# A change to a kernel

A Trainium2 kernel in Tile. Each change is traced through the code before it is run; then its result is given, and at the end why.

## The inputs

From the reference program:

~~~python
kernel_name = 'mk_sandwich_d2_jaxref_r8_d8c273'
~~~

The reference program's inputs, by name, type and shape:

~~~text
L0_attn_x: float32 [4, 1024, 128]
L0_attn_time_decay: float32 [128]
L0_attn_time_first: float32 [128]
L0_attn_time_shift: float32 [1, 1, 128]
L0_attn_Wk: float32 [128, 128]
L0_attn_Wv: float32 [128, 128]
L0_attn_Wr: float32 [128, 128]
L0_attn_Wck: float32 [512, 128]
L0_attn_Wcv: float32 [128, 512]
L0_attn_Wcr: float32 [128, 128]
L0_attn_ln1_w: float32 [128]
L0_attn_ln1_b: float32 [128]
L0_attn_ln2_w: float32 [128]
L0_attn_ln2_b: float32 [128]
L0_ffn_w_gate: float32 [16, 128]
L0_ffn_w1_e: float32 [16, 64, 128]
L0_ffn_w3_e: float32 [16, 64, 128]
L0_ffn_w2_e: float32 [16, 128, 64]
L0_ffn_w1_s: float32 [128, 128]
L0_ffn_w3_s: float32 [128, 128]
L0_ffn_w2_s: float32 [128, 128]
L1_attn_Wq: float32 [128, 128]
L1_attn_Wk: float32 [128, 128]
L1_attn_Wv: float32 [128, 128]
L1_attn_Wbeta: float32 [128, 32]
L1_attn_bbeta: float32 [32]
L1_attn_Wo: float32 [128, 128]
L1_attn_bo: float32 [128]
L1_attn_ln_gamma: float32 [128]
L1_attn_ln_beta: float32 [128]
L1_ffn_attn_norm_w: float32 [128]
L1_ffn_ffn_norm_w: float32 [128]
L1_ffn_wq: float32 [128, 128]
L1_ffn_wk: float32 [32, 128]
L1_ffn_wv: float32 [32, 128]
L1_ffn_wo: float32 [128, 128]
L1_ffn_gate_w: float32 [8, 128]
L1_ffn_expert_w: float32 [8, 128, 128]
~~~

## The kernel

This version passes the check below. Parts that the changes do not touch are left out, as marked.

~~~python
from collections import deque
from contextlib import ExitStack
import numpy as np
import concourse.bass as bass
import concourse.tile as tile
from concourse import mybir
from concourse.masks import make_causal_mask, make_identity
from concourse._compat import with_exitstack
FP = mybir.dt.float32
BF = mybir.dt.bfloat16
AF = mybir.ActivationFunctionType
ALU = mybir.AluOpType
AX = mybir.AxisListType
PSUM = bass.MemoryType.PSUM
P = 128
NB = 4
T = 1024
CH = 512
NH = T // CH
NBLK = T // P
MASKED = -1.0e30
VECS = [
    "time_first", "time_shift", "ln1_w", "ln1_b", "ln2_w", "ln2_b", "bo", "ln_gamma",
    "ln_beta", "attn_norm_w", "ffn_norm_w", "bbeta0", "bbeta1",
]
VI = {n: i for i, n in enumerate(VECS)}
def r3(ap, a):
    return ap.rearrange("p (a b) -> p a b", a=a)
@with_exitstack
def sandwich(ctx: ExitStack, tc: tile.TileContext, x, vecs, cmats, rope, wa, wb, wc, wd, out):
    nc = tc.nc
    const = ctx.enter_context(tc.tile_pool(name="const", bufs=1))
    dram = ctx.enter_context(tc.tile_pool(name="dram", bufs=2, space=bass.MemoryType.DRAM))
    for_a = ExitStack()
    pa = for_a.enter_context(tc.tile_pool(name="pa", bufs=1, side="left"))
    pb = ctx.enter_context(tc.tile_pool(name="pb", bufs=1, side="right"))
    nc.scalar.preload_act_table_set("natural_log_exp_and_others")
    cm = const.tile([P, 3 * P + 64], FP, name="cm")
    nc.sync.dma_start(out=cm, in_=cmats)
    center, mean, selden = (cm[:, i * P : (i + 1) * P] for i in range(3))
    into = r3(cm[:, 3 * P :], 2)
    vt = const.tile([P, len(VECS)], FP, name="vt")
    nc.sync.dma_start(out=vt, in_=vecs)
    def vec(name):
        i = VI[name]
        return vt[:, i : i + 1]
    xT = [const.tile([P, T], FP, name=f"xT{b}") for b in range(NB)]
    means = const.tile([P, NB, NBLK], FP, name="means")
    xtok = {}
    def load_x(b, h):
        xt = pa.tile([P, 4, P], FP, tag="xtok", name="xtok", bufs=2)
        nc.sync.dma_start(out=xt, in_=x[b, h * CH : (h + 1) * CH, :].rearrange("(n p) c -> p n c", p=P))
        xtok[b, h] = xt
    load_x(0, 0)
    wat = pa.tile([P, 12, P], FP, name="wat", bufs=1)
    nc.sync.dma_start(out=wat, in_=wa.rearrange("p (a b) -> p a b", a=12))
    load_x(0, 1)
    wbt = pb.tile([P, 3 * 1024 + 3 * 128 + 16], FP, name="wbt")
    nc.sync.dma_start(out=wbt, in_=wb)
    wct = const.tile([P, 4 * P + 32], FP, name="wct", bufs=1)
    nc.sync.dma_start(out=wct, in_=wc)
    ident = const.tile([P, P], FP, name="ident")
    make_identity(nc, ident)
    def filled(val, name):
        t = const.tile([P, 1], FP, name=name)
        nc.gpsimd.memset(t, val)
        return t
    one = filled(1.0, "one")
    eps5 = filled(1e-5, "eps5")
    eps6 = filled(1e-6, "eps6")
    eps10 = filled(1e-10, "eps10")
    eps11 = filled(1e-11, "eps11")
    class Room:
        def __init__(self, pool, stage, bufs, sbuf=None, own=""):
            self.pool, self.stage, self.bufs, self.sbuf, self.own = pool, stage, bufs, sbuf, own
        def __call__(self, shape, name, dt=FP):
            return self.pool.tile(shape, dt, tag="mm" + self.stage, name=name, bufs=self.bufs)
        def scratch(self, tag, shape=(P, CH), bufs=2):
            return self.sbuf.tile(list(shape), FP, tag=tag + self.own, name=tag, bufs=bufs)
    def chunk(h):
        return slice(h * CH, (h + 1) * CH)
    def rstd(var, eps, scale=1.0, to=None):
        r = var if to is None else to
        nc.scalar.activation(r, var, AF.Ln, bias=eps, scale=scale)
        nc.scalar.activation(r, r, AF.Exp, scale=-0.5)
        return r
    def mean_square(pp, src, bias=0.0):
        sq = pp.scratch("rs")
        nc.scalar.activation(sq, src, AF.Square, bias=bias)
        return project(pp, mean, sq, "ln_v")
    def mean_square_steps(pp, src):
        sq = pp.scratch("rs")
        nc.scalar.activation(sq, src, AF.Square)
        yield
        ps = project(pp, mean, sq, "ln_v")
        yield
        return ps
    def sigmoid(dst, src, plus=0.0):
        nc.vector.tensor_scalar(dst, src, plus, -41.0, ALU.add, ALU.max)
        nc.scalar.activation(dst, dst, AF.Exp, scale=-1.0)
        nc.scalar.activation(dst, dst, AF.Ln, bias=one)
        nc.scalar.activation(dst, dst, AF.Exp, scale=-1.0)
    def project(pp, lhsT, rhs, name):
        ps = pp([P, CH], name)
        nc.tensor.matmul(ps, lhsT=lhsT, rhs=rhs, start=True, stop=True)
        return ps
    def topk(vals, nb, n_e, k, restart, pool):
        v8 = pool.tile([P, nb, 8], FP, name="v8")
        for n in range(nb):
            nc.vector.max(out=v8[:, n, :], in_=vals[:, n, :])
        yield
        shape = [P, nb, n_e]
        thr = v8[:, :, k - 1 : k].to_broadcast(shape)
        sel = pool.tile(shape, FP, name="sel")
        nc.vector.tensor_tensor(sel, vals, thr, op=ALU.is_gt)
        eq = pool.tile(shape, FP, name="eq")
        nc.vector.tensor_tensor(eq, vals, thr, op=ALU.is_equal)
        left = pool.tile([P, nb, 1], FP, name="left")
        yield
        nc.vector.tensor_reduce(left, sel, AX.X, ALU.add)
        nc.vector.tensor_scalar(left, left, -1.0, float(k), ALU.mult, ALU.add)
        nth = pool.tile(shape, FP, name="nth")
        flat = "p n e -> p (n e)"
        nc.vector.tensor_tensor_scan(
            nth.rearrange(flat), restart.rearrange(flat), eq.rearrange(flat), 0.0,
            op0=ALU.mult, op1=ALU.add,
        )
        yield
        nc.vector.tensor_tensor(nth, nth, left.to_broadcast(shape), op=ALU.is_le)
        nc.vector.tensor_mul(eq, eq, nth)
        nc.vector.tensor_add(sel, sel, eq)
        return sel
    def restarts(nb, n_e, pool, name):
        t = pool.tile([P, nb, n_e], FP, name=name, bufs=1)
        nc.gpsimd.memset(t, 1.0)
        nc.gpsimd.memset(t[:, :, 0:1], 0.0)
        return t
    def normalized(w, nb, n_e, plus, pool):
        s = pool.tile([P, nb, 1], FP, name="wsum")
        nc.vector.tensor_reduce(s, w, AX.X, ALU.add)
        if plus:
            nc.vector.tensor_scalar_add(s, s, plus)
        nc.vector.reciprocal(s, s)
        nc.vector.tensor_mul(w, w, s.to_broadcast([P, nb, n_e]))
    nfirst = const.tile([P, 1], FP, name="nfirst")
    nc.gpsimd.tensor_scalar_mul(nfirst, vec("time_first"), -1.0)
    def stage_a(b, pp):
        own = pp.own
        ts = vec("time_shift")
        def buf(tag, shape=(P, CH), bufs=1):
            return pa.tile(list(shape), FP, tag=tag + own, name=tag, bufs=bufs)
        x1 = buf("x1", (P, T))
        h2 = buf("h2", (P, T + 1))
        carry = buf("carry", (P, 4), 2)
        nc.gpsimd.tensor_copy(carry[:, 0:1], ts)
        nc.gpsimd.memset(carry[:, 1:2], 0.0)
        nc.gpsimd.memset(carry[:, 2:3], 1.0)
        nc.gpsimd.memset(carry[:, 3:4], 0.0)
        def chained(tag, which):
            t = buf(tag, (P, CH + 1))
            nc.gpsimd.tensor_copy(t[:, 0:1], carry[:, which : which + 1])
            return t
        def keep(t, which, h):
            if h + 1 < NH:
                nc.gpsimd.tensor_copy(carry[:, which : which + 1], t[:, CH : CH + 1])
        def sigmoid_steps(dst, src, plus=0.0):
            nc.vector.tensor_scalar(dst, src, plus, -41.0, ALU.add, ALU.max)
            yield
            nc.scalar.activation(dst, dst, AF.Exp, scale=-1.0)
            nc.scalar.activation(dst, dst, AF.Ln, bias=one)
            nc.scalar.activation(dst, dst, AF.Exp, scale=-1.0)
            yield
        for h in range(NH):
            c = chunk(h)
            if (b, h) not in xtok:
                load_x(b, h)
            xt = xtok[b, h]
            at = means[:, b, h * 4 : h * 4 + 4]
            nc.vector.tensor_reduce(at, xt, AX.X, ALU.add)
            nc.vector.tensor_scalar_mul(at, at, 1.0 / P)
            nc.gpsimd.tensor_sub(xt, xt, at.unsqueeze(2).to_broadcast([P, 4, P]))
# ... lines 182 to 201 left out
            nc.gpsimd.tensor_sub(xxx, hs[:, 1:], hs[:, :CH])
            nc.vector.scalar_tensor_tensor(xxx, xxx, ts, hs[:, 1:], op0=ALU.mult, op1=ALU.add)
            yield
            k, v, r = buf("k"), buf("v"), buf("r")
# ... lines 206 to 220 left out
            yield
            nc.vector.tensor_tensor_scan(ss[:, 1:], d, ss[:, 1:], ss[:, 0:1], op0=ALU.mult, op1=ALU.add)
            keep(ss, 2, h)
            yield from later_r
# ... lines 225 to 236 left out
            aa = chained("aa", 3)
            nc.vector.tensor_tensor_scan(aa[:, 1:], e1, e2, aa[:, 0:1], op0=ALU.mult, op1=ALU.add)
            keep(aa, 3, h)
            yield
# ... lines 241 to 260 left out
        for h in range(NH):
# ... lines 262 to 264 left out
            nc.gpsimd.tensor_sub(xx2, h2[:, c], now)
            nc.vector.scalar_tensor_tensor(xx2, xx2, ts, now, op0=ALU.mult, op1=ALU.add)
            yield
            rc = buf("r")
# ... lines 269 to 271 left out
            for j in range(4):
                kc = pa.tile([P, CH], FP, tag="kc", name="kc", bufs=4)
# ... lines 274 to 292 left out
    tri = pb.tile([P, 4, 4], FP, name="tri")
# ... lines 294 to 302 left out
    def centered(w3d, n, pool, name):
        m = pool.tile([P, n, 1], FP, name=name, bufs=1)
        nc.vector.tensor_reduce(m, w3d, AX.X, ALU.add)
        nc.vector.tensor_scalar_mul(m, m, 1.0 / P)
        nc.gpsimd.tensor_sub(w3d, w3d, m.to_broadcast([P, n, P]))
# ... lines 308 to 310 left out
    def gates_b(b, pp):
        n1 = []
        ready_b[b] = n1, dram.tile([16, 8, T], FP, tag="rows", name="rows")
        for h in range(NH):
# ... lines 315 to 317 left out
            n1.append(pb.tile([P, CH], FP, tag="n1", name="n1", bufs=2))
# ... lines 319 to 327 left out
        s = pb.tile([P, NBLK, 16], FP, name="s")
# ... lines 329 to 336 left out
        hi = pb.tile([P, NBLK * 4, 2], FP, name="hi")
        lo = pb.tile([P, NBLK * 4, 2], FP, name="lo")
# ... lines 339 to 342 left out
        best = pb.tile([P, NBLK * 4], FP, name="best")
        nc.vector.tensor_max(best, hi[:, :, 0], hi[:, :, 1])
        second = pb.tile([P, NBLK * 4], FP, name="second")
        nc.vector.tensor_tensor(second, hi[:, :, 0], hi[:, :, 1], op=ALU.min)
        other = pb.tile([P, NBLK * 4], FP, name="other")
# ... lines 348 to 354 left out
        gt = pb.tile(shape, FP, name="gt")
        nc.vector.tensor_tensor(gt, theirs, mine, op=ALU.is_gt)
        ge = pb.tile(shape, FP, name="ge")
# ... lines 358 to 361 left out
        allowed = pb.tile([P, NBLK, 4], FP, name="allowed")
        nc.vector.tensor_reduce(allowed, gt, AX.X, ALU.add)
        nc.vector.tensor_single_scalar(allowed, allowed, 2.0, op=ALU.is_lt)
        masked = pb.tile([P, NBLK, 16], FP, name="masked")
# ... lines 366 to 373 left out
        for h in range(NH):
# ... lines 375 to 378 left out
            comb = pb.tile([16, CH], FP, tag="gate", name="comb", bufs=3)
# ... lines 380 to 385 left out
    def gate_of(b, h, j):
        gate = pb.tile([P, CH], FP, tag="gate", name="gate", bufs=3)
        rows = ready_b[b][1].rearrange("(c e) k t -> c (e k) t", e=2)
        nc.sync.dma_start(out=gate, in_=rows[j][:, chunk(h)].unsqueeze(1).to_broadcast([16, 8, CH]))
        return gate
    def stage_b(b, h, pp, bank_y):
        n1, c = ready_b[b][0][h], chunk(h)
        order = [8, 0, 1, 2, 3, 4, 5, 6, 7]
        py = bank_y([P, CH], "y")
        pgs, pups, acts, sigs = {}, {}, {}, {}
        gates = {j: gate_of(b, h, j) for j in range(3)}
        for n in range(len(order) + 3):
# ... lines 398 to 400 left out
            if n - 1 in acts:
                g = sigs[n - 1] = pb.tile([P, CH], FP, tag="g", name="g", bufs=2)
# ... lines 403 to 409 left out
            if n < len(order):
                acts[n] = pb.tile([P, CH], FP, tag="hid", name="hid", bufs=4)
# ... lines 412 to 434 left out
    wrot = const.tile([P, 2, P], FP, name="wrot", bufs=1)
# ... lines 436 to 440 left out
    wbrep = const.tile([P, 2, P], FP, name="wbrep", bufs=1)
# ... lines 442 to 447 left out
    gcenter = const.tile([P, P], FP, name="gcenter", bufs=1)
    nc.vector.tensor_scalar_mul(gcenter, center, vec("ln_gamma"))
    less = const.tile([P, 2], FP, name="less", bufs=1)
    with tc.tile_pool(name="pp0", bufs=1, space=PSUM) as pp0:
        for i, name in enumerate(("bo", "ln_beta")):
            ps = pp0.tile([P, 1], FP, name="less_ps", bufs=1)
# ... lines 454 to 457 left out
    LAG = 8
    def wait_for_it():
        for _ in range(LAG):
            yield
    def stage_c(b, pp, banks=None, then=None):
        own = {"n": 0}
        def state(i):
            if banks is None:
                return pc.tile([P, CH], FP, tag=f"st{i}", name=f"st{i}")
            tags = ["qs", "st0", "qs", "st1", "qs", "beta0", "qs", "st0", "qs", "st1", "beta1", "phi0"]
            tag = tags[own["n"] % len(tags)]
            own["n"] += 1
            return pc.tile([P, CH], FP, tag=tag, name=f"st{i}", bufs={"qs": 5, "st0": 2, "st1": 2}.get(tag, 1))
        behind_c = pc.tile([P, 2, 9], FP, tag="behind_c", name="behind_c")
        for h in range(NH):
            c = chunk(h)
            n2 = pc.tile([P, CH], FP, tag="n2", name="n2", bufs=1)
            if banks is None:
                phi = [pc.tile([P, CH], FP, tag=f"phi{i}", name=f"phi{i}", bufs=1) for i in range(2)]
                beta = [pc.tile([P, CH], FP, tag=f"beta{i}", name=f"beta{i}", bufs=1) for i in range(2)]
            else:
                phi = [
                    banks.tile([P, CH], FP, tag="q", name="q_phi"),
                    pc.tile([P, CH], FP, tag="phi1", name="phi1", bufs=1),
                ]
                beta = [banks.tile([P, CH], FP, tag=f"beta{i}", name=f"beta{i}_ps") for i in range(2)]
            turn = [pc.tile([P, CH], FP, tag="vrep", name=f"turn{i}", bufs=3) for i in range(2)]
# ... lines 485 to 493 left out
            v = pc.tile([P, CH], FP, tag="o", name="v")
            nc.scalar.copy(v, pv)
            yield
            rows = dram.tile([P, CH], FP, tag="v", name="v_rows")
            nc.sync.dma_start(out=rows, in_=v)
            by_e = rows.rearrange("(h e) t -> e h t", e=8)
            for i in range(2):
                straight = project(pp, wqk[i], n2, "qk_ps")
                yield
                u = pc.tile([P, CH], FP, tag="kv", name="u")
                w = pc.tile([P, CH], FP, tag="kv", name="w")
                nc.vector.tensor_mul(u, straight, turn[0])
                turned = project(pp, wrot[:, i, :], n2, "rot_ps")
                yield
                nc.vector.tensor_mul(w, turned, turn[1])
                if banks is None:
                    pbt = project(pp, wbrep[:, i, :], n2, "beta_ps")
# ... lines 511 to 514 left out
                nc.gpsimd.tensor_add(u, u, w)
                nc.vector.tensor_scalar(beta[i], pbt, vec(f"bbeta{i}"), -41.0, ALU.add, ALU.max)
                yield
                nc.vector.tensor_scalar_min(w, u, 0.0)
# ... lines 519 to 523 left out
                yield
                nc.vector.scalar_tensor_tensor(phi[i], u, 0.0, w, op0=ALU.max, op1=ALU.add)
                nc.vector.tensor_scalar(beta[i], beta[i], 0.001, 0.999, ALU.max, ALU.min)
                yield
# ... lines 528 to 530 left out
            def fetch(e):
                values[e] = pc.tile([P, CH], FP, tag="vrep", name="vrep", bufs=3)
                nc.sync.dma_start(out=values[e], in_=by_e[e].unsqueeze(1).to_broadcast([16, 8, CH]))
            def keyed(e):
                kvs[e] = pc.tile([P, CH], FP, tag="kv", name="kv")
                nc.gpsimd.tensor_mul(kvs[e], values.pop(e), k)
            def scan(e, i):
                if i == 0:
                    sts[e] = [state(m) for m in range(2)]
                before = behind_c[:, i, e : e + 1]
                nc.vector.tensor_tensor_scan(
                    sts[e][i], beta[i], kvs[e], before if h else 0.0, op0=ALU.mult, op1=ALU.add,
                )
            def add(e):
                s0, s1 = sts.pop(e)
                if h + 1 < NH:
                    for i, st in enumerate((s0, s1)):
                        nc.scalar.copy(behind_c[:, i, e : e + 1], st[:, CH - 1 : CH])
                if banks is None:
                    sums_e[e] = [pc.tile([P, CH], FP, tag="qs", name="qs", bufs=5)]
                    nc.gpsimd.tensor_add(sums_e[e][0], s0, s1)
                else:
                    sums_e[e] = [s0, s1]
            def times_q(e):
                for s_ in sums_e[e]:
                    nc.vector.tensor_mul(s_, s_, q)
# ... lines 557 to 559 left out
            for n, e in enumerate(order + [None, None, None]):
                if n + 1 < len(order):
                    keyed(order[n + 1])
                if e is not None:
                    scan(e, 0)
                    yield
# ... lines 566 to 569 left out
                if 1 <= n <= len(order):
                    add(order[n - 1])
                yield
                if 2 <= n <= len(order) + 1:
                    times_q(order[n - 2])
                yield
                if n == 3:
# ... lines 577 to 581 left out
                    qz = pc.tile([P, CH], FP, tag="qz", name="qz", bufs=1)
                    nc.scalar.activation(qz, den, AF.Ln, bias=eps6)
                    nc.scalar.activation(qz, qz, AF.Exp, scale=-1.0)
                if n in ((7, 11) if banks is None else (6, 10)):
# ... lines 586 to 595 left out
                    o = pc.tile([P, CH], FP, tag="o", name="o")
# ... lines 597 to 603 left out
            hh = pc.tile([P, CH], FP, tag="kv", name="hh")
            nc.vector.scalar_tensor_tensor(hh, po, bo_c, n2, op0=ALU.add, op1=ALU.add)
            yield
            var = yield from mean_square_steps(pp, hh)
# ... lines 608 to 613 left out
            ho = pc.tile([P, CH], FP, tag="kv", name="ho")
# ... lines 615 to 620 left out
            yield
            yield
            nc.gpsimd.tensor_add(xT[b][:, c], xT[b][:, c], ho)
            yield
            if then is not None:
                yield from then(b, h)
    def whole(steps):
        for _ in steps:
            pass
    pp_c = ctx.enter_context(tc.tile_pool(name="pp1c", bufs=1, space=PSUM))
    banks_b, banks_a, banks_q = ExitStack(), ExitStack(), ExitStack()
    pp_b = banks_b.enter_context(tc.tile_pool(name="pp1b", bufs=1, space=PSUM))
    pp_a = banks_a.enter_context(tc.tile_pool(name="pp1a", bufs=1, space=PSUM))
    SIDE, BEHIND = 3, 12
    rooms_a = [Room(pp_a, "a", 3, pa, f"_{i}") for i in range(SIDE)]
    room_b = Room(pp_b, "b", 3, pb)
    running, waiting = [], list(range(NB))
    count = 0
    while running or waiting:
        if waiting and (len(running) == 0 or (len(running) < SIDE and count >= BEHIND)):
            b = waiting.pop(0)
            running.append(stage_a(b, rooms_a[b % SIDE]))
            count = 0
        running = [g for g in running if not next(g, True)]
        count += 1
    banks_a.close()
    for_a.close()
    pc = ctx.enter_context(tc.tile_pool(name="pc", bufs=2, side="left", reuse_waits="tile"))
    room_c = Room(pp_c, "c", 2, pc)
    pp_q = banks_q.enter_context(tc.tile_pool(name="pp1q", bufs=1, space=PSUM, reuse_waits="tile"))
    whole(gates_b(0, room_b))
    for h in range(NH):
        whole(stage_b(0, h, room_b, room_b))
    whole(stage_c(0, room_c, pp_q))
    pk = ctx.enter_context(tc.tile_pool(name="pk", bufs=1, side="left", reuse_waits="tile"))
    pe = ctx.enter_context(tc.tile_pool(name="pe", bufs=2, side="left", reuse_waits="tile"))
    room_f, room_m = room_c, Room(pp_c, "c", 2, pb)
    wdt = pk.tile([P, 128 + 32 + 32 + 128 + 8], FP, name="wdt")
    nc.sync.dma_start(out=wdt, in_=wd[:, 0:328])
    identb = pk.tile([P, P], BF, name="identb")
    nc.gpsimd.tensor_copy(identb, ident)
    later = pk.tile([P, 4, P], BF, name="later")
    m = pe.tile([P, P], FP, tag="a", name="m", bufs=1)
    make_causal_mask(nc, m, MASKED)
    for k in range(4):
        nc.gpsimd.tensor_copy(later[:, k, :], m)
    wv_d, wo_d, wgate_d = wdt[:, 160:192], wdt[:, 192:320], wdt[:, 320:328]
    restart8 = restarts(4, 8, pk, "restart8")
    QSCALE = float(1.0 / np.sqrt(8).astype(np.float32))
    KROWS, ROWS = 72, 75
    keys_r = [pk.tile([P, 4, CH], BF, name=f"keys_r{i}") for i in range(3)]
    for kr in keys_r:
        nc.gpsimd.memset(kr[64:128], -1.0)
    def parts3(dst, src):
        nc.gpsimd.tensor_sub(src, src, dst[:, 0])
        nc.gpsimd.tensor_copy(dst[:, 1], src)
        nc.gpsimd.tensor_sub(dst[:, 2], src, dst[:, 1])
    def keys_of(b, h):
        return keys_r[(b * NH + h) % 3]
    QT = 2 * P
    n3s, qrs, vas, drams, sums, pavs = {}, {}, {}, {}, {}, {}
    held = deque()
    behind_it = deque()
    moving = deque()
    now, due = [0], []
    def later_on(ticks, fn):
        due.append((now[0] + ticks, fn))
    def heads(b, h):
        c = chunk(h)
        if h == 0:
            vas[b] = pe.tile([P, NBLK, 4, 32], FP, tag="va", name="va")
            nc.gpsimd.memset(vas[b], 0.0)
            nc.gpsimd.memset(vas[b][:, :, :, 8:9], 1.0)
            drams[b] = (
                dram.tile([T // QT, 3, P, QT], BF, tag="dq", name="dq"),
                dram.tile([NH, 3, 32, CH], BF, tag="dk", name="dk"),
            )
        dq, dk = drams[b]
        n3 = n3s[b, h] = pe.tile([P, CH], FP, tag="n3", name="n3", bufs=4)
        a = pe.tile([P, CH], FP, tag="a", name="a", bufs=1)
        var = yield from mean_square_steps(room_f, xT[b][:, c])
        rs = rstd(var, eps5, to=room_f.scratch("rs"))
        both = rstd(var, eps11, scale=1.0 + 1e-6)
        yield
        nc.gpsimd.tensor_mul(n3, xT[b][:, c], rs)
        nc.vector.scalar_tensor_tensor(a, xT[b][:, c], vec("attn_norm_w"), both, op0=ALU.mult, op1=ALU.mult)
        yield
        for w, n, scale, to, name in (
            (wdt[:, 128:160], 32, 1.0, [dk[h]], "k"), (wdt[:, 0:128], P, QSCALE, [dq[2 * h], dq[2 * h + 1]], "q"),
        ):
            ps = room_f([n, CH], name + "_ps")
            nc.tensor.matmul(ps, lhsT=w, rhs=a, start=True, stop=True)
            yield
            whole_ = pe.tile([n, CH], FP, tag="whole", name=name + "w", bufs=1)
            part = pe.tile([n, 3, CH], BF, tag="part", name=name + "p", bufs=1)
            nc.scalar.activation(part[:, 0], ps, AF.Copy, scale=scale)
            nc.scalar.activation(whole_, ps, AF.Copy, scale=scale)
            yield
            parts3(part, whole_)
            yield
            yield
            for n_, to_ in enumerate(to):
                of_ = slice(n_ * CH // len(to), (n_ + 1) * CH // len(to))
                nc.sync.dma_start(out=to_.rearrange("i p t -> p i t"), in_=part[:, :, of_])
            yield
        pv = room_f([P, 4, 32], "v_ps")
        for j in range(4):
            nc.tensor.matmul(pv[:, j, :], lhsT=a[:, j * P : (j + 1) * P], rhs=wv_d, start=True, stop=True)
        yield
        for j in range(4):
            nc.vector.tensor_copy(vas[b][:, h * 4 + j, :, 0:8], r3(pv[:, j, :], 4))
        yield
    def spread_keys(b, h):
        for i in range(3):
            for j in range(3):
                nc.sync.dma_start(
                    out=keys_of(b, h)[3 * i + j : KROWS : 9].rearrange("r g t -> r (g t)"),
                    in_=drams[b][1][h, j].rearrange("(d g) t -> d (g t)", d=8),
                )
            yield
    def spread_queries(b, n):
        qr = qrs[b, n] = pe.tile([P, 16, QT], BF, tag="qr", name="qr", bufs=3)
        for i in range(3):
            for j in range(3):
                nc.sync.dma_start(
                    out=qr[3 * i + j : KROWS : 9].rearrange("r h t -> r (h t)"),
                    in_=drams[b][0][n, i].rearrange("(d h) t -> d (h t)", d=8),
                )
                if j < 2:
                    yield
            yield
    def maxima(b, i):
        qr = qrs[b, i // 2]
        tb = slice(i % 2 * P, (i % 2 + 1) * P)
        half = i // 4
        n_s = (i % 4 + 1) * P
        in_bank = CH // n_s
        ms = pe.tile([P, 2, 16], FP, tag="ms", name="ms", bufs=3)
        def late(h0):
            sc = to_max([P, CH], "sm")
            view = r3(sc[:, : in_bank * n_s], in_bank)
            for k in range(in_bank):
                h = h0 + k
                nc.tensor.matmul(
                    view[:, k, :], lhsT=qr[0:KROWS, h, tb], rhs=keys_of(b, half)[0:KROWS, h // 4, 0:n_s],
                    start=(k == 0), stop=False, skip_group_check=True,
                )
            nc.tensor.matmul(
                view[:, :, n_s - P :], lhsT=identb, rhs=later[:, :in_bank, :], start=False, stop=True,
                skip_group_check=True,
            )
            nc.vector.tensor_reduce(ms[:, 0, h0 : h0 + in_bank], view, AX.X, ALU.max)
        def early(h):
            sc = to_max([P, CH], "sm")
            nc.tensor.matmul(
                sc, lhsT=qr[0:KROWS, h, tb], rhs=keys_of(b, 0)[0:KROWS, h // 4, :], start=True, stop=True
            )
            nc.vector.tensor_reduce(ms[:, 1, h : h + 1], sc, AX.X, ALU.max)
        def rows():
            mp = pe.tile([P, 3, 16], BF, tag="mp", name="mp", bufs=3)
            left = pe.tile([P, 16], FP, tag="ml", name="ml", bufs=3)
            top = ms[:, 0]
            if half:
                nc.vector.tensor_max(top, top, ms[:, 1])
            nc.vector.tensor_copy(mp[:, 0], top)
            nc.vector.tensor_sub(left, top, mp[:, 0])
            nc.vector.tensor_copy(mp[:, 1], left)
            nc.vector.tensor_sub(mp[:, 2], left, mp[:, 1])
            def turned():
                pm = to_max([48, P], "m_ps", BF)
                nc.tensor.transpose(pm, mp.rearrange("p i h -> p (i h)"), identb)
                def kept():
                    mt = pe.tile([48, P], BF, tag="mt", name="mt", bufs=3)
                    nc.vector.tensor_copy(mt, pm)
                    def placed():
                        for k in range(3):
                            nc.sync.dma_start(
                                out=qr[KROWS + k : KROWS + k + 1, :, tb], in_=mt[16 * k : 16 * k + 16, :]
                            )
                    later_on(3, placed)
                later_on(1, kept)
            later_on(5, turned)
        units = [lambda h0=h0: late(h0) for h0 in range(0, 16, in_bank)]
        if half:
            units += [lambda h=h: early(h) for h in range(16)]
        return units + [rows]
    def weighted(b, i):
        qr, va = qrs[b, i // 2], vas[b]
        tb = slice(i % 2 * P, (i % 2 + 1) * P)
        ta = slice(i % 4 * P, (i % 4 + 1) * P)
        def products():
            for _ in range(4):
                j, g, pr = held.popleft()[1:]
                if (j, g) == (0, 0):
                    pavs[b, i] = pp([P, CH], "av")
                nc.tensor.matmul(
                    pavs[b, i][32 * g : 32 * g + 32, :], lhsT=va[:, j, g, :], rhs=pr, start=(j == 0), stop=(j == i),
                )
            if j == i:
                later_on(1, finish)
        def unit(j, g):
            sc = scores([P, CH], "sc")
            nc.tensor.matmul(
                sc, lhsT=keys_of(b, j // 4)[0:ROWS, g, j % 4 * P : (j % 4 + 1) * P], rhs=qr[0:ROWS, 4 * g : 4 * g + 4, tb],
                start=True, stop=True,
            )
            pr = pd.tile([P, CH], FP, tag="pr", name="pr", bufs=9)
            nc.scalar.activation(pr, sc, AF.Exp)
            if j == i:
                every = r3(pr, 4)
                nc.gpsimd.affine_select(
                    out=every, in_=every, compare_op=ALU.is_ge, fill=0.0, base=0,
                    pattern=[[0, 4], [1, P]], channel_multiplier=-1,
                )
            held.append((products, j, g, pr))
            if len(held) > 6:
                held[0][0]()
        def finish():
            av = pd.tile([P, CH], FP, tag="avs", name="av_sb", bufs=1)
            nc.scalar.copy(av, pavs.pop((b, i)))
            if i % 4 == 0:
                sums[b, i // 4] = dram.tile([4, 4, 9, CH], FP, tag="sums", name="sums", bufs=4)
            to = sums[b, i // 4].rearrange("g r d t -> g d r t")
            def stored():
                for g in range(4):
                    nc.sync.dma_start(out=to[g][:, :, ta], in_=r3(av[32 * g : 32 * g + 9, :], 4))
                if i % 4 == 3:
                    behind_it.append(experts(b, i // 4))
            later_on(4, stored)
        return [lambda j=j, g=g: unit(j, g) for j in range(i + 1) for g in range(4)]
    def project_out(b, h):
        n3, of = n3s[b, h], sums.pop((b, h))
        num = pb.tile([P, CH], FP, tag="hid", name="num", bufs=4)
        den = pb.tile([P, CH], FP, tag="gate", name="den", bufs=3)
        heads_of = of.rearrange("g r d t -> (g r) d t")
        nc.sync.dma_start(out=den, in_=heads_of[:, 8:9].to_broadcast([16, 8, CH]))
        nc.sync.dma_start(out=num, in_=heads_of[:, 0:8])
        yield from wait_for_it()
        nc.scalar.activation(den, den, AF.Ln)
        nc.scalar.activation(den, den, AF.Exp, scale=-1.0)
        yield
        yield
        nc.gpsimd.tensor_mul(num, num, den)
        yield
        yield
        yield
        po = room_m([P, CH], "wo_ps")
        nc.tensor.matmul(po, lhsT=wo_d, rhs=num, start=True, stop=True)
        nc.vector.tensor_add(n3, po, n3)
        yield
    def experts(b, h):
        yield from wait_for_it()
        yield from project_out(b, h)
        c = chunk(h)
        hT = n3s[b, h]
        n4 = pd.tile([P, CH], FP, tag="n4", name="n4", bufs=1)
        var = yield from mean_square_steps(room_m, hT)
        rs = rstd(var, eps6)
        yield
        nc.vector.scalar_tensor_tensor(n4, hT, vec("ffn_norm_w"), rs, op0=ALU.mult, op1=ALU.mult)
        yield
        pg = room_m([P, 4, 8], "gate_ps")
        for n in range(4):
            nc.tensor.matmul(pg[:, n, :], lhsT=n4[:, n * P : (n + 1) * P], rhs=wgate_d, start=True, stop=True)
        yield
        lg = pd.tile([P, 4, 8], FP, name="lg")
        nc.vector.tensor_copy(lg, pg)
        yield
        sel = yield from topk(lg, 4, 8, 2, restart8, pd)
        top = pd.tile([P, 4, 1], FP, name="top")
        nc.vector.tensor_reduce(top, lg, AX.X, ALU.max)
        nc.vector.tensor_sub(lg, lg, top.to_broadcast([P, 4, 8]))
        yield
        nc.scalar.activation(lg, lg, AF.Exp)
        yield
        yield
        nc.vector.tensor_mul(sel, sel, lg)
        normalized(sel, 4, 8, 0.0, pd)
        yield
        yield
        yield
        pt = room_m([8, CH], "comb_ps")
        for n in range(4):
            nc.tensor.transpose(pt[:, n * P : (n + 1) * P], sel[:, n, :], ident)
        yield
        comb = pb.tile([8, CH], FP, tag="gate", name="comb", bufs=3)
        nc.scalar.copy(comb, pt)
        yield
        yield
        row = dram.tile([8, CH], FP, tag="row", name="row")
        nc.sync.dma_start(out=row, in_=comb)
        yield
        gates = []
        def spread_gate():
            every = pb.tile([P, CH], FP, tag="gate", name="every", bufs=3)
            nc.sync.dma_start(out=every, in_=row[len(gates)].partition_broadcast(P))
            gates.append(every)
        for e in range(3):
            spread_gate()
        yield from wait_for_it()
        y = room_y([P, CH], "y")
        nc.tensor.matmul(y, lhsT=center, rhs=hT, start=True, stop=False)
        shares = []
        def weigh():
            shares.append(pb.tile([P, CH], FP, tag="hid", name="share", bufs=4))
            nc.gpsimd.tensor_mul(shares[-1], n4, gates[len(shares) - 1])
        for _ in range(2):
            weigh()
            spread_gate()
            yield
        for e in range(8):
            if e < 6:
                weigh()
            if len(gates) < 8:
                spread_gate()
            yield
            nc.tensor.matmul(y, lhsT=wexp[:, e, :], rhs=shares[e], start=False, stop=(e == 7))
            yield
        nc.scalar.copy(n4, y)
        yield
        var = yield from mean_square_steps(room_m, n4)
        rs = rstd(var, eps5)
        yield
        nc.vector.tensor_mul(n4, n4, rs)
        yield
        nc.gpsimd.tensor_add(n4, n4, xT[b][:, c])
        yield
        yield
        px = room_m([P, 4, P], "x_t")
        for j in range(4):
            nc.tensor.transpose(px[:, j, :], n4[:, j * P : (j + 1) * P], ident)
        yield
        last = pb.tile([P, 4, P], FP, tag="g", name="last", bufs=2)
        nc.vector.tensor_add(last, px, means[:, b, h * 4 : h * 4 + 4].unsqueeze(2).to_broadcast([P, 4, P]))
        for _ in range(4):
            yield
        nc.sync.dma_start(
            out=out[b, h * CH : (h + 1) * CH, :].rearrange("(n p) c -> p n c", p=P), in_=last,
        )
        yield
    AHEAD = 2
    blocks = [(b, i) for b in range(NB) for i in range(NBLK)]
    def units_of(n):
        first = weighted(*blocks[n])
        second = []
        if n + AHEAD < len(blocks):
            b, i = blocks[n + AHEAD]
            while moving:
                whole(moving.popleft())
            assert (b, i // 2) in qrs
            second = maxima(b, i)
        done = 0
        for k, u in enumerate(first):
            yield u
            while done < len(second) and (done + 1) * len(first) <= (k + 1) * len(second):
                yield second[done]
                done += 1
        yield from second[done:]
    ready = set()
    def headed(b, h):
        yield from heads(b, h)
        ready.add((b, h))
    def front():
        for b in range(1, NB):
            yield from stage_c(b, room_f, then=headed)
    def experts16(b):
        if b not in ready_b:
            yield from gates_b(b, room_m)
        for h in range(NH):
            if (b, h) not in ready_16:
                yield from stage_b(b, h, room_m, room_y)
    coming = front()
    PER_TICK, PER_TICK_BEHIND = 0.65, 0.85
    owed = [0.0, 0.0]
    def advance():
        if next(coming, True):
            owed[0] = -1.0e9
    def tick():
        now[0] += 1
        while due and min(due, key=lambda d: d[0])[0] <= now[0]:
            first = min(due, key=lambda d: d[0])
            due.remove(first)
            first[1]()
        if moving and next(moving[0], True):
            moving.popleft()
        owed[0] += PER_TICK
        if owed[0] >= 1.0:
            owed[0] -= 1.0
            advance()
        owed[1] = min(owed[1] + PER_TICK_BEHIND, 1.9)
        if behind_it and owed[1] >= 1.0:
            owed[1] -= 1.0
            if next(behind_it[0], True):
                behind_it.popleft()
    for h in range(NH):
        whole(heads(0, h))
        whole(spread_keys(0, h))
        for n in range(2 - h):
            whole(spread_queries(0, n + 2 * h))
    ready_16 = {(1, 0)}
    whole(gates_b(1, room_b))
    whole(stage_b(1, 0, room_b, room_b))
    banks_q.close()
    banks_b.close()
    pd = ctx.enter_context(tc.tile_pool(name="pd", bufs=2, side="right", reuse_waits="tile"))
    pm, ps, pav, py_ = (
        ctx.enter_context(tc.tile_pool(name="pp2" + n, bufs=1, space=PSUM, reuse_waits="tile")) for n in "msdy"
    )
    to_max, scores, pp, room_y = Room(pm, "m", 2), Room(ps, "s", 2), Room(pav, "d", 1), Room(py_, "y", 1)
    wexp = pd.tile([P, 8, P], FP, name="wexp", bufs=1)
    nc.sync.dma_start(out=wexp, in_=wd[:, 328:].rearrange("p (e o) -> p e o", e=8))
    centered(wexp, 8, pd, "wmean")
    with tc.manual_schedule():
        for b in (1, 2):
            behind_it.append(experts16(b))
        for n in range(AHEAD):
            for u in maxima(*blocks[n]):
                u()
                tick()
        for n, (b, i) in enumerate(blocks):
            if i == 0:
                while (b, 1) not in ready and b:
                    advance()
                if b:
                    later_on(6, lambda b=b: moving.append(spread_keys(b, 1)))
                    later_on(6, lambda b=b: moving.append(spread_queries(b, 2)))
            if i == 2:
                later_on(4, lambda b=b: moving.append(spread_queries(b, 3)))
            if i == 5 and b + 1 < NB:
                while (b + 1, 0) not in ready:
                    advance()
                moving.append(spread_keys(b + 1, 0))
                moving.append(spread_queries(b + 1, 0))
            if i == 6 and b + 3 < NB:
                behind_it.append(experts16(b + 3))
            if i == 6 and b + 1 < NB:
                later_on(4, lambda b=b: moving.append(spread_queries(b + 1, 1)))
            for u in units_of(n):
                u()
                tick()
        while held:
            held[0][0]()
            tick()
        while due or behind_it:
            tick()
def _constants():
    cmats = np.zeros((P, 3 * P + 64), np.float32)
    cmats[:, :P] = np.eye(P, dtype=np.float32) - np.float32(1 / P)
    cmats[:, P : 2 * P] = np.float32(1 / P)
    head = np.arange(P) // 8
    row = np.arange(P)
    cmats[:, 2 * P : 3 * P] = head[:, None] == (row % 16)[None, :]
    for i in range(2):
        cmats[:, 3 * P + 48 * i : 3 * P + 48 * i + 16] = head[:, None] == np.arange(16)[None, :]
    inv = np.float32(1.0) / np.power(np.float32(10000.0), np.arange(0, 8, 2, dtype=np.float32) / np.float32(8))
    freq = np.arange(T, dtype=np.float32)[:, None] * inv.astype(np.float32)[None, :]
    cos, sin = np.cos(freq).T, np.sin(freq).T
    rope = np.zeros((P, 2, T), np.float32)
    for p in range(P):
        rope[p, 0] = cos[p % 4]
        rope[p, 1] = sin[p % 4] if p % 8 >= 4 else -sin[p % 4]
    return cmats, rope.reshape(P, -1)
def _arrays(i):
    cmats, rope = _constants()
    a = {n: np.asarray(v) for n, v in i.items()}
    L0, F0, L1, F1 = "L0_attn_", "L0_ffn_", "L1_attn_", "L1_ffn_"
    bbeta = a[L1 + "bbeta"].reshape(16, 2)
    by_name = {
        "time_first": a[L0 + "time_first"], "time_shift": a[L0 + "time_shift"].reshape(P),
        "ln1_w": a[L0 + "ln1_w"], "ln1_b": a[L0 + "ln1_b"], "ln2_w": a[L0 + "ln2_w"], "ln2_b": a[L0 + "ln2_b"],
        "bo": a[L1 + "bo"], "ln_gamma": a[L1 + "ln_gamma"], "ln_beta": a[L1 + "ln_beta"],
        "attn_norm_w": a[F1 + "attn_norm_w"], "ffn_norm_w": a[F1 + "ffn_norm_w"],
        "bbeta0": np.repeat(bbeta[:, 0], 8), "bbeta1": np.repeat(bbeta[:, 1], 8),
    }
    def rows(w):
        return w.reshape(-1, P, w.shape[1]).transpose(1, 0, 2).reshape(P, -1)
    wa = [a[L0 + "Wk"].T, a[L0 + "Wv"].T, a[L0 + "Wr"].T, a[L0 + "Wck"].T, rows(a[L0 + "Wcv"].T), a[L0 + "Wcr"].T]
    wb = [
        a[F0 + "w1_e"].reshape(1024, P).T, a[F0 + "w3_e"].reshape(1024, P).T,
        rows(a[F0 + "w2_e"].transpose(0, 2, 1).reshape(1024, P)),
        a[F0 + "w1_s"].T, a[F0 + "w3_s"].T, a[F0 + "w2_s"].T, a[F0 + "w_gate"].T,
    ]
    wo_rows = a[L1 + "Wo"].reshape(16, 2, 4, P).transpose(2, 1, 0, 3).reshape(P, P)
    wc = [a[L1 + "Wq"], a[L1 + "Wk"], a[L1 + "Wv"], wo_rows, a[L1 + "Wbeta"]]
    def by_d(w):
        return w.reshape(P, -1, 8).transpose(0, 2, 1).reshape(P, -1)
    wd = [
        by_d(a[F1 + "wq"].T), by_d(a[F1 + "wk"].T), a[F1 + "wv"].T, a[F1 + "wo"].T, a[F1 + "gate_w"].T,
        a[F1 + "expert_w"].reshape(1024, P).T,
    ]
    return {
        "x": a[L0 + "x"], "vecs": np.stack([by_name[n] for n in VECS], axis=1), "cmats": cmats, "rope": rope,
        **{n: np.concatenate(w, axis=1) for n, w in (("wa", wa), ("wb", wb), ("wc", wc), ("wd", wd))},
    }
def kernel(**inputs):
    import concourse.bacc as _bacc
    from concourse.bass_utils import run_bass_kernel_spmd as _run
    nc = _bacc.Bacc("TRN2", target_bir_lowering=False, num_devices=1)
    arrays, args = {}, []
    for name, a in _arrays(inputs).items():
        a = np.ascontiguousarray(a)
        arrays[f"in_{name}_dram"] = a
        args.append(nc.dram_tensor(f"in_{name}_dram", a.shape, mybir.dt.from_np(a.dtype), kind="ExternalInput").ap())
    out = nc.dram_tensor("out_0_dram", (NB, T, P), FP, kind="ExternalOutput").ap()
    with tile.TileContext(nc) as tc:
        sandwich(tc, *args, out)
    r = _run(nc, [arrays], core_ids=[0])
    return r.results[0]["out_0_dram"]
~~~

## The check

Each version is built for the chip and then run in the instruction-level simulator with its race detector on. The run must end, and the outputs must be finite and agree with the reference within bounds. A version can fail by a data race, a semaphore race, a deadlock, NaN or inf, wrong values, a read of memory that it has not written, or a refusal by the build. The simulator fills memory that was never written with NaN and refuses most reads of bytes that still belong to an earlier tile. Tile gives a tile its slot at its first write; tiles of one tag take their slots in the order in which the code first writes them, while other ready work may be reordered; a deadlock over slots is found when the kernel is built.

## Change 1, to the kernel above

~~~diff
--- before.py
+++ after.py
@@ -91,6 +91,7 @@
     def mean_square_steps(pp, src):
         sq = pp.scratch("rs")
         nc.scalar.activation(sq, src, AF.Square)
+        yield
         yield
         ps = project(pp, mean, sq, "ln_v")
         yield
@@ -705,6 +706,7 @@
         nc.gpsimd.tensor_mul(n3, xT[b][:, c], rs)
         nc.vector.scalar_tensor_tensor(a, xT[b][:, c], vec("attn_norm_w"), both, op0=ALU.mult, op1=ALU.mult)
         yield
+        yield
         for w, n, scale, to, name in (
             (wdt[:, 128:160], 32, 1.0, [dk[h]], "k"), (wdt[:, 0:128], P, QSCALE, [dq[2 * h], dq[2 * h + 1]], "q"),
         ):
@@ -797,9 +799,10 @@
                             nc.sync.dma_start(
                                 out=qr[KROWS + k : KROWS + k + 1, :, tb], in_=mt[16 * k : 16 * k + 16, :]
                             )
+                        placed_rows.add((b, i))
                     later_on(3, placed)
                 later_on(1, kept)
-            later_on(5, turned)
+            later_on(9, turned)
         units = [lambda h0=h0: late(h0) for h0 in range(0, 16, in_bank)]
         if half:
             units += [lambda h=h: early(h) for h in range(16)]
@@ -977,6 +980,7 @@
                 done += 1
         yield from second[done:]
     ready = set()
+    placed_rows = set()
     def headed(b, h):
         yield from heads(b, h)
         ready.add((b, h))
@@ -1055,6 +1059,8 @@
                 behind_it.append(experts16(b + 3))
             if i == 6 and b + 1 < NB:
                 later_on(4, lambda b=b: moving.append(spread_queries(b + 1, 1)))
+            while (b, i) not in placed_rows:
+                tick()
             for u in units_of(n):
                 u()
                 tick()
~~~

### Trace

1. The hunks in order:
 - `mean_square_steps`: a second `yield` between the Square into `sq` (tag "rs") and `project`.
 - `heads`: a second `yield` after `n3` and `a` are written, before the k/q matmuls.
 - `maxima`: `placed_rows.add((b, i))` after the three row DMAs into `qr`; `turned` moves from 5 to 9 ticks after `rows` (tiles `mp`, `pm`, `mt`).
 - `placed_rows = set()` beside `ready`.
 - Main loop: `while (b, i) not in placed_rows: tick()` before `units_of(n)`.

2. Names. Is `placed_rows` bound before its first use? `placed` runs only from `tick`, called in the manual-schedule section after the assignment; it is a closure over a local of `sandwich`, as `due` is. `b, i` in `placed` are the parameters of `maxima`; no loop there rebinds them (`placed` loops over k). The keys are therefore the block tuples the main loop tests.

3. First trips. `maxima(0,0)`: in_bank = 4, four late units plus `rows`, 5 ticks. `rows` runs at now=4, so `turned` fires at 13, `kept` at 14, `placed` at 17. `maxima(0,1)` has 8+1 units, so the prologue ends at now=14. Without a guard, block (0,0) would be emitted before its rows 72..74 of `qr` were written, and `unit` reads `qr[0:ROWS, ...]` with ROWS=75. The new loop ticks three times to 17, and `placed` is emitted first. Closed by `while (b, i) not in placed_rows`.

4. Block (0,1): `rows` at now=13, `turned` 22, `kept` 23, `placed` 26. Block (0,0) starts at 17 and spends 4 + 17 ticks, to 38. No waiting is needed.

5. A middle trip. For block n, `rows` is the last unit of `units_of(n-2)`, because `second` is spread to finish with `first`. With `rows` at tick T, `placed` is at T+13. Block n-1 spends at least 21 ticks (i=0: 4 plus maxima of i=2, 17); i=6 spends 28+5. The last case, block (3,6) with no `second`, spends 28. The guard never spins there, and cannot spin for ever, since each entry of `due` is drained by `tick`.

6. Does the longer life of `mp` exhaust bufs=3? It lives 9 ticks from `rows` to `turned`; successive `rows` are at least 9 ticks apart in the prologue and 21 later. At 22 the second `turned` runs; the third `rows` comes near 37. At most two are live.

7. Does `pm` jam the tag "mmm" with 2 slots? `turned` to `kept` is still one tick, so at most one unit allocates `sc` between them, and each unit reduces its own `sc` at once. The three wait ticks emit no units.

8. `qr` has 3 buffers. Could a late `placed` land in a reassigned slot? `spread_queries(b, 3)` is queued at i==2 plus 4 ticks, reusing the slot of n=0, whose blocks 0 and 1 have been placed and emitted by then. The guard places rows before any block starts.

9. Extra yields and PSUM. Tag "mmc" (2 slots) is shared by `room_f` and `room_m`. The new `yield` in `mean_square_steps` comes before `project`, so of its own tiles only `sq` in SBUF is held. The one in `heads` follows the last read of `var` (`both`, in the scalar_tensor_tensor). Neither lengthens the life of a "mmc" tile. "rs" in pc is used by `front` alone, in pb by the serial `behind_it`; two buffers cover `sq` and `rs`.

10. Pace. A batch is about 304 ticks, near 198 front steps at 0.65; front gains ten yields per batch, each `experts` two. Could `n3` (bufs=4) be rewritten before its reader is emitted? `heads(2,0)` needs `experts(0,0)` done, queued after block (0,3). Front reaches `heads(2,0)` only after stage_c(1) and most of stage_c(2), or is forced at (1,5), near tick 500; `experts(0,0)` is about 80 steps behind the stage_b work. A slower front loosens `va` as well, and `ready` still guards the keys. The yields of stage_b and gates_b are partly left out, so this margin is an estimate.

11. Phase. Relative phase of front and behind shifts by a few steps, which matters to the "mmc" slots if one side holds two "mmc" tiles across a yield; printed lines of `heads` and `experts` hold one. Stage_b's are unseen.

12. Weighing: no fault found. The riskiest access is block (0,0)'s read of `qr` rows 72..74, ordered by the guard loop. A pass is forecast; the residual risk is a slot cycle through the shifted pace.

Verdict before the run: it passes the check (chance of passing: 88 in 100).

### Result

The version passed the check. It also gave the right result on a Trainium2 chip.

## Why change 1 passed

A near version read memory that it had not written, or went out of bounds:

~~~text
RuntimeError: Attempt to read data for sbuf tensor qr_2165 (id: 418) accessed memory that's potentially conflicting with
  - k_705 (line 152, id: 128)
  - xxx_1015 (line 152, id: 180)
~~~

From that version to this one:

~~~diff
--- before.py
+++ after.py
@@ -800,4 +800,5 @@
                                 out=qr[KROWS + k : KROWS + k + 1, :, tb], in_=mt[16 * k : 16 * k + 16, :]
                             )
+                        placed_rows.add((b, i))
                     later_on(3, placed)
                 later_on(1, kept)
@@ -980,4 +981,5 @@
         yield from second[done:]
     ready = set()
+    placed_rows = set()
     def headed(b, h):
         yield from heads(b, h)
@@ -1058,4 +1060,6 @@
             if i == 6 and b + 1 < NB:
                 later_on(4, lambda b=b: moving.append(spread_queries(b + 1, 1)))
+            while (b, i) not in placed_rows:
+                tick()
             for u in units_of(n):
                 u()
~~~

The easiest place to break is the first score matmul. `later_on(9, turned)` delays the rows that `placed` writes into `qr[KROWS + k : KROWS + k + 1, :, tb]`, rows 72 to 74. `unit` reads `qr[0:ROWS, ...]`, 75 rows.

For block (0,0), `rows` runs at tick 4, so `turned` fires at 13, `kept` at 14 and `placed` at 17. The prologue has 5 + 9 = 14 units and ends at tick 14. With the old delay of 5, `placed` came at 13, one tick before the block; that alone protected the passing kernel.

The near version has the delay of 9 without the guard. Its first `unit` of block (0,0) is emitted at tick 14, before anything has written those three rows. Its message names `qr_2165` over bytes of `k_705` and `xxx_1015`, tiles of the closed pool `pa`. The pair is likely this matmul; the message names neither instruction nor rows.

`while (b, i) not in placed_rows: tick()` adds three ticks, so `placed` is emitted first and Tile sees a write before the read. The deciding rule comes from the stated check: most reads of bytes still belonging to an earlier tile are refused. Later blocks have at least 21 ticks against the 13 needed, so the guard does not spin there.

The trace in hindsight. The forecast was right. Step 3 decided it; steps 4 and 5 recount correctly.

Step 3: "block (0,0) would be emitted before its rows" holds only for its first unit; the second comes at tick 19, after 17.

Step 9: "used by `front` alone" is false: `whole(stage_c(0, room_c, pp_q))` and `whole(heads(0, h))` use the same `pc` scratch earlier. `room_b` is built on `pb` as well, though whether it uses "rs" there lies in left-out lines.

Step 10: "most of `stage_c(2)`" is false: `then(b, h)` stands inside `for h in range(NH)`, so `heads(2,0)` follows the first of two chunks.

The "about 80 steps" in step 10 fits the length of `experts` itself, whose printed yields come to 82 with the change; it is not a distance behind the `stage_b` work, whose length lies in left-out lines. Step 11 leaves `stage_b` unseen. The result settles those slot doubts for this version.

To carry over. When a change delays the instructions that fill part of a tile in a tick-driven schedule, count the ticks to the first reader, above all in the short prologue. Check that any guard waits on the point where the write is emitted.
